# A change to a kernel

A Trainium2 kernel in Tile. Each change is traced through the code before it is run; then its result is given, and at the end why.

## The inputs

The reference program's inputs, by name, type and shape:

~~~text
x: float32 [3327, 256]
adj: float32 [3327, 3327]
L0_gnn_W1: float32 [64, 256]
L0_gnn_W2: float32 [64, 64]
L0_gnn_W3: float32 [64, 256]
L0_gnn_U1: float32 [2, 256, 256]
L0_gnn_U2: float32 [2, 256, 256]
L0_gnn_ln_g: float32 [256]
L0_gnn_ln_b: float32 [256]
L1_gnn_W_proj: float32 [256, 256]
L1_gnn_b_proj: float32 [256]
L1_gnn_W_gcn: float32 [256, 256]
L1_gnn_b_gcn: float32 [256]
L2_gnn_W: float32 [256, 256]
L2_gnn_a: float32 [512]
L3_gnn_W: float32 [256, 256]
L3_gnn_a: float32 [512, 1]
~~~

## The kernel

This version passes the check below. Parts that the changes do not touch are left out, as marked.

~~~python
import math
from contextlib import ExitStack
import concourse.bass as bass
import concourse.tile as tile
from concourse import bass_isa, mybir
from concourse.masks import make_identity
from concourse._compat import with_exitstack
F32 = mybir.dt.float32
BF16 = mybir.dt.bfloat16
I32 = mybir.dt.int32
U8 = mybir.dt.uint8
I8 = mybir.dt.int8
# ... lines 13 to 17 left out
P = 128
N = 3327
NT = 26
NP = NT * P
LAST = N - (NT - 1) * P
D = 256
DA = 64
XW = D + 2
HB = NT // 2
QB = [range(0, 7), range(7, 14), range(14, 20), range(20, 26)]
SUB = 1664
ROUNDS = 5
ON_ACT = [2, 1, 1, 2, 1]
JB = 4
FG = 3
# ... lines 33 to 43 left out
GROUP = 3
# ... lines 45 to 72 left out
):
# ... lines 74 to 77 left out
    dram = ctx.enter_context(tc.tile_pool(name="dram", bufs=1, space=DRAM))
# ... lines 79 to 102 left out
        st = small.tile([P, 6], F32, name="bn_st")
# ... lines 104 to 135 left out
        nc.vector.scalar_tensor_tensor(val, eq, t, val, ALU.mult, ALU.add, accum_out=accum)
    zz_d = dram.tile([NP, D], F32, name="zz_d")
    xf_d = dram.tile([NP, D], F32, name="xf_d")
    xf2_d = dram.tile([NP, D], F32, name="xf2_d")
    def layer0_general(l0):
        wp = l0.enter_context(tc.tile_pool(name="l0w", bufs=1))
# ... lines 142 to 145 left out
        tp = l0.enter_context(tc.tile_pool(name="l0t", bufs=2))
        sp = l0.enter_context(tc.tile_pool(name="l0s", bufs=2))
# ... lines 148 to 154 left out
        u1s = wp.tile([P, 2, 2, D], F32, name="u1s")
        u2s = wp.tile([P, 2, 2, D], F32, name="u2s")
# ... lines 157 to 160 left out
        kt = wp.tile([P, NP], F32, name="kt")
        def x_tile(name):
            return xp.tile([P, NT, XW], F32, tag="x", name=name)
        h = x_tile("h0")
# ... lines 165 to 169 left out
        for it in range(NT):
# ... lines 171 to 178 left out
        for it in range(NT):
# ... lines 180 to 182 left out
        def neighbours(s, it, xf):
            acc = ps_bufs["pool"].tile([P, XW], F32, tag="acc", name="acc")
            w = XW if s == 0 else D
            for hb in range(2):
                blk = ap_.tile([P, HB, P], F32, tag="blk", name="blk")
                nc.sync.dma_start(blk, adj_t[it, :, hb * HB : (hb + 1) * HB, :])
                if it // HB == hb:
                    nc.gpsimd.tensor_tensor(blk[:, it % HB, :], blk[:, it % HB, :], ident, ALU.add)
                for j in range(HB):
                    jc = hb * HB + j
                    nc.tensor.matmul(
                        acc[:, :w], blk[:, j, :], xf[:, jc, :w], start=(jc == 0), stop=(jc == NT - 1)
                    )
            if s == 0:
                nc.vector.reciprocal(rr[:, it : it + 1], acc[:, D : D + 1])
            row = tp.tile([P, D], F32, tag="xf_row", name="xf_row")
            nc.scalar.mul(row, acc[:, :D], rr[:, it : it + 1])
            if s == 0:
                nc.sync.dma_start(xf_d[it * P : (it + 1) * P, :], row)
            return row_t(row, tp, "xft", GROUP + 1)
        def probabilities(s, it, xa):
# ... lines 204 to 215 left out
            for c0, cw in CHUNKS:
                pl = ps_big()
# ... lines 218 to 229 left out
        def nucleus(ps_, on_act, between):
# ... lines 231 to 236 left out
            base = sp.tile([P, GROUP], F32, tag="base", name="base")
# ... lines 238 to 254 left out
            def take(c):
# ... lines 256 to 305 left out
        xa, xf = h, h
        groups = [list(range(i, min(i + GROUP, NT))) for i in range(0, NT, GROUP)]
        for s in range(2):
            xa_next = x_tile("xa1") if s == 0 else None
            if s == 1:
                xf = x_tile("xf1")
                nc.sync.dma_start(xf[:, :, :D], xf_d.rearrange("(t p) d -> p t d", p=P))
            for tiles in groups:
# ... lines 314 to 321 left out
                for i, it in enumerate(tiles):
# ... lines 323 to 325 left out
                        base = tp.tile([P, D], F32, tag="base", name="base_row")
                        nc.sync.dma_start(base, zz_d[it * P : (it + 1) * P, :])
                    norm = keep_nucleus(ps_[i], t[:, i : i + 1])
# ... lines 329 to 348 left out
            xa = xa_next
    def layers123_general(g):
        psum = g.enter_context(tc.tile_pool(name="psum_g", bufs=1, space=PSUM))
        ps_bufs.update(pool=psum, big=2, small=2)
        res = g.enter_context(tc.tile_pool(name="res", bufs=1))
# ... lines 354 to 358 left out
        wps = load_kxn(w_proj, "wps", res)
        wgs = load_kxn(w_gcn, "wgs", res)
        g_b = bcast_row(ln_g, D, "g_b", res)
        b_b = bcast_row(ln_b, D, "b_b", res)
        bp = res.tile([P, 2], F32, name="bp")
        nc.sync.dma_start(bp, b_proj.rearrange("(c p) -> p c", p=P))
        bg = bcast_row(b_gcn, D, "bg", res)
        def weights_of(w, a, name):
# ... lines 367 to 370 left out
            for c in range(2):
                for k in range(2):
                    junk = work.tile([P, D], F32, tag="junk_w", bufs=1, name="junk_w")
                    nc.vector.scalar_tensor_tensor(
                        junk, t[:, c, :D], 1.0, ab[:, k * D : (k + 1) * D], ALU.mult, ALU.mult,
                        accum_out=t[:, c, D + k : D + k + 1],
# ... lines 377 to 401 left out
        for span in spans:
# ... lines 403 to 410 left out
        for span in spans:
# ... lines 412 to 424 left out
            for k, it in enumerate(span):
                ht = normed_t(xs[:, it, :], mv1, rstd, k)
                ps = ps_small()
                for m in range(2):
                    for c in range(2):
                        nc.tensor.matmul(
                            ps[:, m * P : (m + 1) * P], wps[:, c, m * P : (m + 1) * P], ht[:, c, :],
# ... lines 432 to 434 left out
                for m in range(2):
                    nc.scalar.activation(h2[:, m, :], ps[:, m * P : (m + 1) * P], AF.Tanh, bias=bp[:, m : m + 1])
                ps = ps_small()
                for c in range(2):
                    nc.tensor.matmul(ps[:, :D], h2[:, c, :], wgs[:, c, :], start=(c == 0), stop=(c == 1))
                nc.scalar.copy(gw[:, it, :D], ps[:, :D])
# ... lines 441 to 445 left out
        def load_adj_rows(pool, it, **kw):
            t = pool.tile([P, NP], F32, tag="adj", name="adj_rows", **kw)
# ... lines 448 to 453 left out
        with tc.tile_pool(name="l1g", bufs=2) as lg, tc.tile_pool(name="l1g1", bufs=1) as lg1:
            for it in range(NT):
                ar = load_adj_rows(lg, it)
                fl = lg1.tile([P, NP], F32, tag="fl", name="fl")
# ... lines 458 to 467 left out
                junk = lg1.tile([P, NP], BF16, tag="junk", name="junk")
                nc.vector.memset(t, 2.0**-126)
                for r in range(30):
# ... lines 471 to 478 left out
                    nc.vector.tensor_scalar(junk, fl, cand, None, ALU.is_ge, ALU.add, accum_out=cnt)
                    nc.vector.scalar_tensor_tensor(cnt, cnt, float(TOP_K), cand, ALU.is_ge, ALU.mult)
                    nc.vector.tensor_tensor(t, t, cnt, ALU.max)
                def ties(val):
                    above = small.tile([P, 1], F32, name="above")
                    nc.vector.tensor_scalar(junk, val, t, None, ALU.is_gt, ALU.add, accum_out=above)
# ... lines 485 to 487 left out
                eq = lg1.tile([P, NP], BF16, tag="eq", name="eq")
                cs = lg1.tile([P, NP], F32, tag="cs", name="cs")
# ... lines 490 to 493 left out
        def attention(xin, w, eye, finish):
# ... lines 495 to 497 left out
            for span in spans:
                mv = stats_tile("mv_a")
                for k, it in enumerate(span):
                    stats_of(mv[:, k, :], xin[:, it, :])
                rstd = rstd_of(mv, "rstd_a", len(span))
                for k, it in enumerate(span):
# ... lines 504 to 509 left out
                    nc.scalar.copy(wh[:, it, :D], ps[:, :D])
                    nc.vector.tensor_copy(sd[:, it, :], ps[:, D : D + 2])
            with tc.tile_pool(name="att", bufs=2) as at, tc.tile_pool(name="att1", bufs=1) as at1:
                dk = at1.tile([P, NP], F32, name="dk")
                for quad in QUADS:
                    pb = ps_big()
                    for k, jc in enumerate(quad):
                        nc.tensor.transpose(
                            pb[:, k * P : (k + 1) * P], sd[:, jc, 1:2].to_broadcast([P, P]), ident
                        )
                    nc.scalar.copy(dk[:, quad[0] * P : (quad[-1] + 1) * P], pb[:, : len(quad) * P])
# ... lines 521 to 526 left out
                if not eye:
# ... lines 528 to 537 left out
                    nc.scalar.copy(whsum, ps[:, :D])
                def rows_ahead(span):
                    n = len(span)
                    top = at.tile([P, 4], F32, tag="top", name="top")
                    for k, it in enumerate(span):
                        pos = at.tile([P, NP], U8, tag="pos", name="pos_rows")
                        nc.sync.dma_start(pos, pos_d[it])
                        junk = at.tile([P, NP], BF16, tag="junk", bufs=1, name="junk")
                        nc.vector.tensor_tensor_reduce(
                            junk[:, :N], pos[:, :N], dk[:, :N], 1.0, 0.0, ALU.mult, ALU.max,
                            accum_out=top[:, k : k + 1],
                        )
                    nc.vector.tensor_scalar(top[:, :n], top[:, :n], low, None, ALU.add)
                    s, d = (sd[:, span[0] : span[-1] + 1, q] for q in range(2))
# ... lines 552 to 562 left out
                    for q in range(2):
# ... lines 564 to 568 left out
                        nc.scalar.copy(out_[:, q, : n * P], pb[:, : n * P])
                    return out_
                sb = rows_ahead(spans[0])
                for i, span in enumerate(spans):
                    n = len(span)
# ... lines 574 to 576 left out
                    for j0 in range(0, NT, JB):
                        nj = min(JB, NT - j0)
                        blk = at.tile([P, 4, JB, P], F32, tag="blk", bufs=3, name="blk_a")
                        nc.sync.dma_start(
                            blk[:, :n, :nj, :],
                            adj_t[span[0] : span[-1] + 1, :, j0 : j0 + nj, :].rearrange("t p j i -> p t j i"),
                        )
                        for j in range(nj):
                            jc = j0 + j
                            if eye and jc in span:
                                k = jc - span[0]
                                nc.vector.tensor_tensor(blk[:, k, j, :], blk[:, k, j, :], ident, ALU.max)
                            e1 = at.tile([P, 4 * P], F32, tag="e1", bufs=3, name="e1")
                            e2 = at.tile([P, 4 * P], F32, tag="e2", bufs=3, name="e2")
                            nc.scalar.activation(e1[:, :m], sb[:, 0, :m], AF.Exp, bias=sd[:, jc, 1:2])
                            nc.scalar.activation(e2[:, :m], sb[:, 1, :m], AF.Exp, bias=d2[:, jc : jc + 1])
                            nc.vector.tensor_tensor(e1[:, :m], e1[:, :m], e2[:, :m], ALU.max)
                            e1v = e1.rearrange("p (t i) -> p t i", t=4)[:, :n, :]
# ... lines 595 to 597 left out
                            for k in range(n):
                                nc.tensor.matmul(
                                    pos_[k], e1[:, k * P : (k + 1) * P], wh[:, jc, :],
                                    start=(jc == 0), stop=(jc == NT - 1),
                                )
                        if j0 == 2 * JB and i + 1 < len(spans):
                            sb_next = rows_ahead(spans[i + 1])
                    for k, it in enumerate(span):
# ... lines 606 to 636 left out
    pos_d = dram.tile([NT, P, NP], U8, name="pos_d")
    sign_d = dram.tile([NT, P, NT, P], I8, name="sign_d")
    spans = [list(range(i, min(i + 4, NT))) for i in range(0, NT, 4)]
    minus_half = const.tile([P, 1], F32, name="minus_half")
    nc.vector.memset(minus_half, -0.5)
    def layers(fast):
# ... lines 643 to 645 left out
        big = fast.enter_context(tc.tile_pool(name="big", bufs=1, reuse_waits="tile"))
        psf = fast.enter_context(tc.tile_pool(name="psum_f", bufs=1, space=PSUM))
        def ps_wide():
            return psf.tile([P, 2 * 512], F32, tag="wide", bufs=2, name="ps_wide")
        def ps_acc():
            return psf.tile([P, 512], F32, tag="acc", name="ps_acc0")
# ... lines 652 to 655 left out
        def slot(tag, shape, name, dtype=F32):
            return big.tile(shape, dtype, tag=tag, name=name)
        def nodes(tags, w, name):
            ts = [slot(tag, [P, HB, w], f"{name}_{n}") for n, tag in enumerate(tags)]
            return lambda it: ts[it // HB][:, it % HB, :]
# ... lines 661 to 675 left out
        def layer0(wp, mp, ap_, tp, sp):
            def turned(src, tag, bufs):
                t = tp.tile([P, 2, P], F32, tag=tag, bufs=bufs, name=tag)
                transposed(src, t.rearrange("p c r -> p (c r)"))
                return t
            q_d = dram.tile([2, NT, DA, P], F32, name="q_d")
            wkq = wp.tile([P, 2, 2, P], F32, name="wkq")
            for f in range(2):
                nc.sync.dma_start(
                    wkq[:, f, :, f * DA : (f + 1) * DA], w3t.rearrange("(c p) n -> p c n", p=P)
                )
            w12 = ap_.tile([P, 7 * P], F32, tag="blk", name="w12")
            nc.sync.dma_start(w12[:DA, :D], w1)
            nc.sync.dma_start(w12[:DA, D : D + DA], w2t)
            for c in range(2):
                ps = ps_row()
                nc.tensor.matmul(
                    ps[:, :DA], w12[:DA, c * P : (c + 1) * P], w12[:DA, D : D + DA], start=True, stop=True
                )
                for f in range(2):
                    nc.scalar.copy(wkq[:, f, c, (1 - f) * DA : (2 - f) * DA], ps[:, :DA])
# ... lines 697 to 699 left out
            shares = wp.tile([P, 4, FG], F32, name="shares")
            for n, share in enumerate((TOP_P - 3e-5, TOP_P - 3.1e-5, TOP_P, 1.0 - TOP_P)):
                nc.vector.memset(shares[:, n, :], share)
            rr = wp.tile([P, NT], F32, name="rr")
            kt = slot("kt", [P, 2, NP // 2], "keys")
            below = slot("bl", [P, NP], "below")
            junk = mp.tile([P, NP], I8, name="junk_a")
            def e_slot(k):
                return slot(f"e{k}", [P, NP], f"e{k}")
            def u_tiles(s):
                pair = []
                for u, name in ((u1t, "u1s"), (u2t, "u2s")):
                    t = wp.tile([P, 2, D], F32, tag=name, name=name)
                    nc.sync.dma_start(t, u[s].rearrange("(c p) n -> p c n", p=P))
                    pair.append(t)
                return pair
            def keys_of(xt, s, it):
                ps = ps_row()
                f, i = divmod(it, HB)
                for c in range(2):
# ... lines 720 to 734 stand in the diff
                    stats_of(mv[:, k, :], h(it)[:, :D])
                nc.vector.tensor_scalar(mv[:, :n, 1], mv[:, :n, 1], EPS, None, ALU.add)
                nc.scalar.activation(mv[:, :n, 1], mv[:, :n, 1], AF.Sqrt)
                nc.vector.reciprocal(mv[:, :n, 1], mv[:, :n, 1])
                for k, it in enumerate(span):
                    row = h(it)[:, :D]
# ... lines 741 to 749 stand in the diff
                    n = len(chunks)
                    blk = ap_.tile([P, 7, P], F32, tag="blk", name="blk")
                    nc.sync.dma_start(blk[:, :n, :], adj_t[it, :, chunks[0] : chunks[0] + n, :])
                    if s == 0:
                        sg = tp.tile([P, 7, P], I8, tag="sg", bufs=1, name="sg")
                        nc.scalar.activation(sg[:, :n, :], blk[:, :n, :], AF.Sign)
                        nc.sync.dma_start(sign_d[it, :, chunks[0] : chunks[0] + n, :], sg[:, :n, :])
                    if it in chunks:
                        j = it - chunks[0]
                        nc.gpsimd.tensor_tensor(blk[:, j, :], blk[:, j, :], ident, ALU.add)
                    for j, jc in enumerate(chunks):
                        nc.tensor.matmul(
                            acc[:, :w], blk[:, j, :], xf(jc)[:, :w], start=(jc == 0), stop=(jc == NT - 1)
                        )
                    yield
                yield
                if s == 0:
                    nc.vector.reciprocal(rr[:, it : it + 1], acc[:, D : D + 1])
# ... lines 768 to 775 stand in the diff
                    base = tp.tile([P, D], F32, tag="base", bufs=1, name="base_row")
                    nc.sync.dma_start(base, zz_d[it * P : (it + 1) * P, :])
                xf_in = tp.tile([P, D], F32, tag="xf_in", name="xf_in")
                nc.sync.dma_start(xf_in, (xf_d, xf2_d)[s][it * P : (it + 1) * P, :])
                po = ps_out0()[:, :D]
                def products(wt, j0, m):
                    for k in range(m):
                        jc = j0 + k
                        nc.tensor.matmul(
                            po, wt[:, k * P : (k + 1) * P], xa(jc)[:, :D], start=(jc == 0), stop=(jc == NT - 1)
                        )
                ready = None
                for j0 in range(0, NT, 8):
                    m = min(8, NT - j0)
                    pt = ps_wide()
                    for k in range(m):
                        jc = j0 + k
                        nc.tensor.transpose(pt[:, k * P : (k + 1) * P], e[:, jc * P : (jc + 1) * P], ident)
                    wt = tp.tile([P, 8 * P], F32, tag="wt", name="wt")
                    nc.scalar.copy(wt[:, : m * P], pt[:, : m * P])
                    if ready:
# ... lines 797 to 802 stand in the diff
                else:
                    row = tp.tile([P, D], F32, tag="xa_row", bufs=1, name="xa_row")
                nc.scalar.mul(row, po, norm)
                yield
# ... lines 807 to 812 stand in the diff
                        nc.tensor.matmul(
                            pz[:, :D], lhs[:, cc, :], u[:, cc, :],
                            start=(n == 0 and cc == 0), stop=(n == 1 and cc == 1),
# ... lines 816 to 828 stand in the diff
                    return sp.tile([P, n, FG], F32, tag=name, name=name)
                T = slice(tiles[0], tiles[-1] + 1)
# ... lines 831 to 858 stand in the diff
                                pl[:, f * 512 : f * 512 + cw], q[f * DA : (f + 1) * DA, :],
# ... lines 860 to 872 stand in the diff
                v = sm("v", 8)
                V = v[:, :, G]
                c, aim, want = v[:, 3, G], v[:, 4, G], v[:, 6, G]
                x2, l1 = sm("x2", 4), sm("l1", 4)
                nc.vector.tensor_tensor(V[:, 0::2], Z.unsqueeze(1).to_broadcast([P, 4, g]), shares[:, :, G], ALU.mult)
                nc.vector.reciprocal(rz, Z)
                nc.vector.tensor_scalar(lz, Z.bitcast(I32), 1.0 / LOG, -127 / LOG * ONE - math.log(N), ALU.mult, ALU.add)
# ... lines 880 to 888 left out
                for i in range(g):
                    nc.vector.scalar_tensor_tensor(
                        below[:, :SUB], es[i][:, :SUB], v[:, 3, i : i + 1], es[i][:, :SUB],
                        ALU.is_lt, ALU.mult, accum_out=bq[:, i : i + 1],
                    )
                    if i < PARTS - 2:
                        yield
                for i in range(g, PARTS - 2):
                    yield
                nc.vector.scalar_tensor_tensor(x2[:, 0, G], bq, N / SUB, rz, ALU.mult, ALU.mult)
                nc.vector.scalar_tensor_tensor(x2[:, 1, G], c, ALPHA, rz, ALU.mult, ALU.mult)
                nc.vector.tensor_scalar(x2[:, 1, G], x2[:, 1, G], 1.0 - TOP_P, None, ALU.add)
                nc.vector.tensor_scalar(x2[:, 0:2, G], x2[:, 0:2, G], 1e-3, 0.8, ALU.max, ALU.min)
                nc.vector.tensor_scalar(x2[:, 2:4, G], x2[:, 0:2, G], -1.0, 1.0, ALU.mult, ALU.add)
                nc.vector.tensor_copy(l1[:, :, G], x2[:, :, G].bitcast(I32))
# ... lines 904 to 909 left out
                yield
                st = sm("st", 4)
                m, d = sm("m", 2), sm("d", 2)
                minus, ga, sa = sm("minus"), sm("ga"), sm("sa")
                nc.gpsimd.memset(st[:, 1, G], 0.0)
                nc.gpsimd.memset(st[:, 3, G], 3.0)
                for r in range(ROUNDS):
                    on_act = list(range(g - ON_ACT[r], g)) if g > 1 else []
# ... lines 918 to 925 stand in the diff
                        for i, n in on_act2[part : part + 1]:
                            nc.scalar.activation(
                                junk, es[i], (AF.Relu, AF.Sign)[n], bias=minus[:, 0, i : i + 1],
                                accum_out=(ga, sa)[n][:, 0, i : i + 1],
                            )
                        for i in on_dve[part : part + 1]:
                            nc.vector.scalar_tensor_tensor(
                                below, es[i], v[:, 3, i : i + 1], es[i], ALU.is_ge, ALU.mult,
                                accum_out=v[:, 1, i : i + 1],
                            )
                        yield
                    if on_act:
                        nc.vector.scalar_tensor_tensor(sa[:, 0, A], sa[:, 0, A], float(NP), v[:, 3, A], ALU.add, ALU.mult)
# ... lines 939 to 952 left out
                    al = ALPHA if r < ROUNDS - 1 else ALPHA_LAST
# ... lines 954 to 959 left out
                w9, run9, kept8 = (sp.tile([P, FG, n], F32, tag=q, name=q) for q, n in (("w9", 9), ("run9", 9), ("kept8", 8)))
                norm = sm("norm")[:, 0, G]
                for i, it in enumerate(tiles):
                    e = es[i]
                    b = slice(i, i + 1)
                    nc.vector.scalar_tensor_tensor(
                        below, e, v[:, 3, b], e, ALU.is_lt, ALU.mult, accum_out=bel[:, b]
                    )
                    nc.vector.max(w9[:, i, 1:9], below)
                    yield
                    nc.vector.tensor_tensor(w9[:, i, 0:1], want[:, b], bel[:, b], ALU.subtract)
                    nc.vector.tensor_tensor_scan(run9[:, i], starts, w9[:, i], 0.0, ALU.mult, ALU.add)
                    nc.vector.scalar_tensor_tensor(
                        kept8[:, i], run9[:, i, 0:8], 0.0, w9[:, i, 1:9], ALU.is_lt, ALU.mult, accum_out=tot8[:, b]
                    )
                    nc.vector.scalar_tensor_tensor(kept8[:, i], kept8[:, i], 0.0, kept8[:, i], ALU.is_equal, ALU.max)
                    nc.vector.tensor_reduce(least[:, b], kept8[:, i], AX.X, ALU.min)
                    nc.vector.scalar_tensor_tensor(e, e, least[:, b], e, ALU.is_ge, ALU.mult, accum_out=kept[:, b])
                    nc.vector.reciprocal(norm[:, b], kept[:, b])
# ... lines 979 to 995 stand in the diff
                    running.sort(key=lambda r: not r[1])
# ... lines 997 to 1027 stand in the diff
                for t, w in ((wps, w_proj), (wgs, w_gcn)):
                    nc.sync.dma_start(t, w.rearrange("(c p) n -> p c n", p=P))
                for t, v in ((g_b, ln_g), (b_b, ln_b)):
                    nc.sync.dma_start(t, bass.AP(tensor=v.tensor, offset=v.offset, ap=[[0, P], [1, D]]))
                nc.sync.dma_start(bp, b_proj.rearrange("(c p) -> p c", p=P))
                xs_ = nodes(("e2", "e3"), D, "xs")
# ... lines 1034 to 1042 stand in the diff
                hz, ht, h2 = (temps[:, it % 4, n, :] for n in range(3))
                nc.sync.dma_start(hz, zz_d[it * P : (it + 1) * P, :])
                scaled_by(hz, hz, norm_of(hz, sp, "mv_z"))
                nc.gpsimd.tensor_tensor(hz, hz, g_b, ALU.mult)
                nc.gpsimd.tensor_tensor(xs_(it), xs_(it), b_b, ALU.add)
                yield
                nc.vector.tensor_tensor(xs_(it), xs_(it), hz, ALU.add)
                scaled_by(hz, xs_(it), norm_of(xs_(it), sp, "mv_1"))
                transposed(hz, ht, relu=True)
                yield
                ps = ps_row()
                for m in range(2):
                    for c in range(2):
                        nc.tensor.matmul(
                            ps[:, m * P : (m + 1) * P], wps[:, c, m * P : (m + 1) * P],
                            ht[:, c * P : (c + 1) * P], start=(c == 0), stop=(c == 1),
                        )
                for m in range(2):
                    nc.scalar.activation(
                        h2[:, m * P : (m + 1) * P], ps[:, m * P : (m + 1) * P], AF.Tanh, bias=bp[:, m : m + 1]
                    )
                yield
                ps = ps_row()
                for c in range(2):
                    nc.tensor.matmul(
                        ps[:, :D], h2[:, c * P : (c + 1) * P], wgs[:, c, :], start=(c == 0), stop=(c == 1)
# ... lines 1069 to 1087 stand in the diff
            ap_ = l0.enter_context(tc.tile_pool(name="f0adj", bufs=3, reuse_waits="tile"))
            tp = l0.enter_context(tc.tile_pool(name="f0t", bufs=2, reuse_waits="tile"))
            sp = l0.enter_context(tc.tile_pool(name="f0s", bufs=3, reuse_waits="tile"))
            xs, gw = layer0(wp, mp, ap_, tp, sp)
        late = fast.enter_context(tc.tile_pool(name="late", bufs=1, reuse_waits="tile"))
        def weights_of(w, a, name):
            t = late.tile([P, 2, D + 2], F32, name=name)
# ... lines 1095 to 1097 left out
            for c in range(2):
                for k in range(2):
                    junk = late.tile([P, D], F32, tag="fin_a", bufs=2, name="junk_w")
                    nc.vector.scalar_tensor_tensor(
                        junk, t[:, c, :D], 1.0, ab[:, k * D : (k + 1) * D], ALU.mult, ALU.mult,
                        accum_out=t[:, c, D + k : D + k + 1],
# ... lines 1104 to 1113 left out
        pos_first = slot("kt", [P, 4, NP], "pos_first", U8)
        class Entry:
            def __init__(self, name, w, wh, dk_tag, eye):
# ... lines 1117 to 1119 left out
                self.dk = slot(dk_tag, [P, NP], f"dk{name}")
                self.tops = late.tile([P, 4, len(spans)], F32, name=f"tops{name}")
# ... lines 1122 to 1136 left out
            def tile_in(self, it, src):
# ... lines 1138 to 1149 left out
                nc.scalar.copy(wh, ps[:, : D + 2])
# ... lines 1151 to 1158 left out
            def spread(self, i):
                quad = spans[i]
                cols = slice(quad[0] * P, (quad[-1] + 1) * P)
                pb = ps_spread()
                for k, jc in enumerate(quad):
                    nc.tensor.transpose(
                        pb[:, k * P : (k + 1) * P], self.d2[:, jc, 1:2].to_broadcast([P, P]), ident
                    )
                nc.scalar.copy(self.dk[:, cols], pb[:, : len(quad) * P])
                for k in range(len(spans[0])):
                    junk = late.tile([P, 512], BF16, tag="junk_f", bufs=2, name="junk_f")
                    nc.vector.tensor_tensor_reduce(
                        junk[:, : len(quad) * P], pos_first[:, k, cols], self.dk[:, cols],
                        1.0, 0.0, ALU.mult, ALU.max, accum_out=self.tops[:, k, i : i + 1],
# ... lines 1173 to 1178 left out
        ends = [span[-1] for span in spans]
        places = [slot(f"e{4 + n}", [P, 2, HB * P], f"blk1_{n}") for n in range(2)]
        entry2 = Entry("2", w2l, nodes(("a0", "a1"), D + 2, "wh2"), "bl", True)
        with tc.tile_pool(name="l1", bufs=2, reuse_waits="tile") as l1:
            po2 = None
            for it in range(NT):
# ... lines 1185 to 1187 left out
                for hb in range(2):
                    filt = places[hb][:, it % 2, :]
                    nc.sync.dma_start(
                        filt, adj_t[it, :, hb * HB : (hb + 1) * HB, :].rearrange("p j i -> p (j i)")
# ... lines 1192 to 1194 left out
                    for j in range(HB):
                        jc = hb * HB + j
                        nc.tensor.matmul(
                            po, filt[:, j * P : (j + 1) * P], gw(jc), start=(jc == 0), stop=(jc == NT - 1)
                        )
                ar = slot(f"e{it % 2}", [P, NP], "adj_rows")
# ... lines 1201 to 1205 left out
                pos = pos_first[:, it, :] if it in spans[0] else l1.tile([P, NP], U8, tag="pos", name="pos")
                nc.vector.tensor_scalar(
                    pos[:, :N], ar[:, :N], 0.0, None, ALU.is_gt, ALU.add, accum_out=counts[:, it : it + 1]
# ... lines 1209 to 1215 left out
                if it in ends:
                    entry2.spread(ends.index(it))
        att = fast.enter_context(tc.tile_pool(name="att", bufs=1, reuse_waits="tile"))
        e0, e4, e5 = (slot(f"e{k}", [P, NP], f"places{k}") for k in (0, 4, 5))
        exps = [e0[:, 1024 * k : 1024 * (k + 1)] for k in range(3)]
        exps2 = [t[:, :1024] for t in (e4, e5)]
        exps, exps2 = ([t.rearrange("p (t j i) -> p t j i", t=4, j=2) for t in ts] for ts in (exps, exps2))
        sbs = [e5[:, 1024 * k : 1024 * (k + 1)].rearrange("p (q m) -> p q m", q=2) for k in (1, 2)]
        junk = e4[:, 1024 : 1024 + NP // 2].bitcast(BF16)
        count = [0, 0]
        def attention(entry, finish, following=None):
            wh, sd, d2, eye = entry.wh, entry.sd, entry.d2, entry.eye
            todo = []
            def scores_of(span, top):
                n = len(span)
                nc.vector.tensor_scalar(top[:, :n], top[:, :n], entry.low, None, ALU.add)
                s, d = (sd[:, span[0] : span[-1] + 1, q] for q in range(2))
# ... lines 1233 to 1244 left out
                for q in range(2):
# ... lines 1246 to 1250 left out
                    nc.scalar.copy(out_[:, q, : n * P], pb[:, : n * P])
                return out_
            top = late.tile([P, 4], F32, tag="top", bufs=2, name="top")
            nc.vector.tensor_reduce(top, entry.tops, AX.X, ALU.max)
            sb = scores_of(spans[0], top)
            for i, span in enumerate(spans):
                n = len(span)
                m = n * P
                ahead = spans[i + 1] if i + 1 < len(spans) else []
# ... lines 1260 to 1263 left out
                if not eye:
                    pb = ps_spread()
                    for k, it in enumerate(span):
# ... lines 1267 to 1269 left out
                    alone = slot(f"a{i % 2}", [P, 4 * P], "alone")
                    nc.scalar.copy(alone[:, :m], pb[:, :m])
                for b, j0 in enumerate(range(0, NT, JB)):
                    nj = min(JB, NT - j0)
                    blk = att.tile([P, 4 * JB * P + NP], I8, tag="blk", bufs=4, name="blk_s")
                    signs = blk[:, : 4 * JB * P].rearrange("p (t j i) -> p t j i", t=4, j=JB)
                    nc.sync.dma_start(
                        signs[:, :n, :nj, :],
                        sign_d[span[0] : span[-1] + 1, :, j0 : j0 + nj, :].rearrange("t p j i -> p t j i"),
                    )
                    for j in range(0, nj, 2):
                        jc = j0 + j
                        for q in range(2):
                            if eye and jc + q in span:
                                own = signs[:, jc + q - span[0], j + q, :]
                                nc.vector.tensor_tensor(own, own, ident, ALU.max)
                        e1, e2 = exps[count[1] % 3][:, :n], exps2[count[1] % 2][:, :n]
                        count[1] += 1
                        for q in range(2):
                            nc.scalar.activation(e1[:, :, q, :], s0, AF.Exp, bias=sd[:, jc + q, 1:2])
                            nc.scalar.activation(e2[:, :, q, :], s1, AF.Exp, bias=d2[:, jc + q, 0:1])
                        nc.vector.tensor_tensor(e1, e1, e2, ALU.max)
                        nc.vector.scalar_tensor_tensor(
                            e1, signs[:, :n, j : j + 2, :], 0.0, e1, ALU.is_gt, ALU.min
                        )
                        for q in range(2):
                            for k in range(n):
                                nc.tensor.matmul(
                                    pos_[k], e1[:, k, q, :], wh(jc + q)[:, : D + 1],
                                    start=(jc + q == 0), stop=(eye and jc + q == NT - 1),
                                )
                    if 1 <= b <= len(ahead):
                        pos = blk[:, 4 * JB * P :].bitcast(U8)
                        nc.sync.dma_start(pos, pos_d[ahead[b - 1]])
                        nc.vector.tensor_tensor_reduce(
                            junk[:, :N], pos[:, :N], entry.dk[:, :N], 1.0, 0.0, ALU.mult, ALU.max,
                            accum_out=top[:, b - 1 : b],
# ... lines 1307 to 1309 left out
                    if b > 1 and todo:
                        todo.pop(0)()
                for k, it in enumerate(span):
                    if not eye:
                        nc.tensor.matmul(
                            pos_[k], alone[:, k * P : (k + 1) * P], entry.part, start=False, stop=True
# ... lines 1316 to 1320 left out
                if following is not None:
                    todo += [lambda it=it: following.tile_in(it, xn(it)) for it in span]
                    todo.append(lambda i=i: following.spread(i))
            for work in todo:
                work()
        entry3 = Entry("3", w3l, nodes(("h0", "h1"), D + 2, "wh3"), "e1", False)
# ... lines 1327 to 1354 left out
        nc.vector.tensor_scalar(valid, ident[:, LAST : LAST + 1], -1.0, 1.0, ALU.mult, ALU.add)
# ... lines 1356 to 1377 left out
):
    import numpy as np
    import concourse.bacc as bacc
    from concourse.bass_utils import run_bass_kernel_spmd
# ... lines 1382 to 1408 left out
    for name, a in arrays.items():
        a = np.ascontiguousarray(a)
        ins[f"in_{name}"] = a
        aps.append(nc.dram_tensor(f"in_{name}", a.shape, mybir.dt.from_np(a.dtype), kind="ExternalInput").ap())
    aps.append(nc.dram_tensor("out_x", (N, D), F32, kind="ExternalOutput").ap())
# ... lines 1414 to 1416 left out
~~~

## The check

Each version is built for the chip and then run in the instruction-level simulator with its race detector on. The run must end, and the outputs must be finite and agree with the reference within bounds. A version can fail by a data race, a semaphore race, a deadlock, NaN or inf, wrong values, a read of memory that it has not written, or a refusal by the build. The simulator fills memory that was never written with NaN and refuses most reads of bytes that still belong to an earlier tile. Tile gives a tile its slot at its first write; tiles of one tag take their slots in the order in which the code first writes them, while other ready work may be reordered; a deadlock over slots is found when the kernel is built.

## Change 1, to the kernel above

~~~diff
--- before.py
+++ after.py
@@ -720,15 +720,22 @@
                     nc.tensor.matmul(ps[:, :P], wkq[:, f, c, :], xt[:, c, :], start=(c == 0), stop=(c == 1))
                 b, o = f * DA, (1 - f) * DA
                 nc.scalar.copy(kt[b : b + DA, s, i * P : (i + 1) * P], ps[b : b + DA, :P])
+                if it == NT - 1:
+                    c = i * P + LAST
+                    nc.scalar.copy(kt[b : b + DA, s, c : c + P - LAST], kt[b : b + DA, s, 2 * c - i * P - P : c])
                 qs = tp.tile([P, P], F32, tag="qs", name="qs")
                 nc.scalar.copy(qs[o : o + DA, :], ps[o : o + DA, :P])
                 nc.sync.dma_start(q_d[s, it], qs[o : o + DA, :])
+            gone = {n: [set(), set()] for n in ("keyed", "asked", "read", "summed")}
+            gone["near"] = [0, 0]
+            made = {"x2": None, "us": [None, None], "entry": None}
+            spans_h = [list(range(f * HB + k, min(f * HB + k + 4, f * HB + HB))) for f in range(2) for k in range(0, HB, 4)]
             h = nodes(("h0", "h1"), XW, "h")
             nc.gpsimd.memset(h(NT - 1), 0.0)
             for it in range(NT):
                 for a, b in rows_to_load(it):
                     nc.sync.dma_start(h(it)[a:b, :D], x[it * P + a : it * P + b])
-            for span in spans:
+            for span in [spans_h[k] for n in range(4) for k in (n, n + 4)]:
                 n = len(span)
                 mv = sp.tile([P, 4, 2], F32, tag="mv0", name="mv0")
                 for k, it in enumerate(span):
@@ -741,9 +748,12 @@
                     scaled_by(row, row, mv[:, k, :])
                     nc.scalar.activation(row, row, AF.Relu)
                     keys_of(turned(row, "xt", 2), 0, it)
+                    gone["keyed"][0].add(it)
             for it in range(NT):
                 nc.gpsimd.memset(h(it)[:, D:], 1.0)
             def neighbours(s, it, xf):
+                if s:
+                    yield from until(lambda: made["x2"])
                 acc = ps_acc()
                 w = XW if s == 0 else D
                 for chunks in QB:
@@ -768,8 +778,9 @@
                 row = tp.tile([P, D], F32, tag="xf_row", name="xf_row")
                 nc.scalar.mul(row, acc[:, :D], rr[:, it : it + 1])
                 nc.sync.dma_start((xf_d, xf2_d)[s][it * P : (it + 1) * P, :], row)
+                gone["near"][s] += 1
                 yield
-            def weighted(s, it, e, norm, xa, xa_next, us):
+            def weighted(s, it, e, norm, xa, xa_next):
                 if s == 0:
                     base = h(it)[:, :D]
                 else:
@@ -797,6 +808,7 @@
                         products(*ready)
                     ready = wt, j0, m
                     yield
+                gone["read"][s].add(it)
                 products(*ready)
                 if s == 0:
                     row = xa_next(it)[:, :D]
@@ -807,6 +819,8 @@
                 xt = turned(row, "xt", 2)
                 xft = turned(xf_in, "xft", 2)
                 yield
+                yield from until(lambda: made["us"][s])
+                us = made["us"][s]
                 pz = ps_row()
                 for n, (lhs, u) in enumerate(((xft, us[0]), (xt, us[1]))):
                     for cc in range(2):
@@ -816,13 +830,15 @@
                         )
                 if s == 0:
                     keys_of(xt, 1, it)
+                    gone["keyed"][1].add(it)
                 yield
                 zrow = tp.tile([P, D], F32, tag="zrow", bufs=1, name="zrow")
                 nc.vector.tensor_tensor(zrow, pz[:, :D], base, ALU.add)
                 nc.sync.dma_start(zz_d[it * P : (it + 1) * P, :], zrow)
+                gone["summed"][s].add(it)
                 yield
             PARTS = 4
-            def group(s, tiles, xa, xf, xa_next, us, slots, products_of, also):
+            def group(s, tiles, xa, xf, xa_next, slots, near, also):
                 g = len(tiles)
                 es = []
                 def sm(name, n=1):
@@ -831,28 +847,36 @@
                 short, end, Z, bel, tot8, least, kept = (left[:, s, n, T] for n in range(7))
                 nm = sm("nm")
                 def evicted(e, pl, c0, cw, n, mx):
-                    parts = [(slice(0, 2), cw, n)] if cw == 512 else [(0, cw, n), (1, cw - 1, n + 1)]
-                    for f, w, k in parts:
-                        nc.vector.tensor_scalar(
-                            e.rearrange("p (f c) -> p f c", f=2)[:, f, c0 : c0 + w],
-                            pl.rearrange("p (f c) -> p f c", f=2)[:, f, :w],
-                            1.0, None, ALU.mult, ALU.max, accum_out=mx[:, k : k + 1],
-                        )
-                def scaled(i, e, mx):
+                    nc.vector.tensor_scalar(
+                        e.rearrange("p (f c) -> p f c", f=2)[:, :, c0 : c0 + cw],
+                        pl.rearrange("p (f c) -> p f c", f=2)[:, :, :cw],
+                        1.0, None, ALU.mult, ALU.max, accum_out=mx[:, n : n + 1],
+                    )
+                def scaled(i, mx):
+                    e = es[i]
                     nc.vector.tensor_reduce(nm[:, 0, i : i + 1], mx, AX.X, ALU.max, negate=True)
                     nc.scalar.activation(
                         e[:, :N], e[:, :N], AF.Exp, bias=nm[:, 0, i : i + 1], accum_out=Z[:, i : i + 1]
                     )
                     nc.gpsimd.memset(e[:, N:], 0.0)
-                last = None
+                last, mx = [], None
                 for i, it in enumerate(tiles):
-                    q = tp.tile([P, P], F32, tag="q", name="q")
-                    for f in range(2):
-                        nc.sync.dma_start(q[f * DA : (f + 1) * DA, :], q_d[s, it])
-                    e = slots(it)
-                    es.append(e)
-                    mx = sp.tile([P, 5], F32, tag="mx", name="mx")
                     for n, (c0, cw) in enumerate(HALF_CHUNKS):
+                        keys = {h * HB + k // P for h in range(2) for k in range(c0, c0 + cw, P)}
+                        if n == 0:
+                            keys = keys | {it}
+                        ready = lambda: keys <= gone["keyed"][s] and (n or slots(s, it, False))
+                        if not ready():
+                            if last:
+                                evicted(*last.pop())
+                            yield from until(ready)
+                        if n == 0:
+                            q = tp.tile([P, P], F32, tag="q", name="q")
+                            for f in range(2):
+                                nc.sync.dma_start(q[f * DA : (f + 1) * DA, :], q_d[s, it])
+                            e = slots(s, it, True)
+                            es.append(e)
+                            before, mx = mx, sp.tile([P, 4], F32, tag="mx", name="mx")
                         pl = ps_wide()
                         for f in range(2):
                             nc.tensor.matmul(
@@ -860,13 +884,14 @@
                                 kt[f * DA : (f + 1) * DA, s, c0 : c0 + cw], start=True, stop=True,
                             )
                         if last:
-                            evicted(*last)
+                            evicted(*last.pop())
                         if i and n == 0:
-                            scaled(i - 1, es[i - 1], last[-1])
-                        last = e, pl, c0, cw, n, mx
+                            scaled(i - 1, before)
+                        last.append((e, pl, c0, cw, n, mx))
                         yield True
-                evicted(*last)
-                scaled(g - 1, es[g - 1], last[-1])
+                    gone["asked"][s].add(it)
+                evicted(*last.pop())
+                scaled(g - 1, mx)
                 yield
                 G = slice(0, g)
                 lz, k, gr, u0, bq, rz, a = (sm(n)[:, 0, G] for n in ("lz", "k", "gr", "u0", "bq", "rz", "a"))
@@ -918,8 +943,7 @@
                     A = slice(on_act[0], g) if on_act else None
                     if on_act:
                         nc.scalar.mul(minus[:, 0, A], v[:, 3, A], -1.0)
-                    if r >= ROUNDS - len(products_of):
-                        also.append(neighbours(s, products_of[r - ROUNDS + len(products_of)], xf))
+                    also += [neighbours(s, it, xf) for it in near[r * len(near) // ROUNDS : (r + 1) * len(near) // ROUNDS]]
                     on_act2 = [(i, n) for i in on_act for n in range(2)]
                     on_dve = [i for i in range(g) if i not in on_act]
                     for part in range(PARTS):
@@ -979,17 +1003,21 @@
                     nc.gpsimd.tensor_copy(left[:, s, 0:2, it], run9[:, i, 0:9:8])
                     yield
                     yield
-                    also.append(weighted(s, it, e, norm[:, b], xa, xa_next, us))
+                    also.append(weighted(s, it, e, norm[:, b], xa, xa_next))
                     yield
-            def overlapped(makers, apart, later=(), when=None):
+            def until(test):
+                while not test():
+                    yield
+            def overlapped(begun):
                 running, also, tick = [], [], 0
-                makers = list(makers)
-                waiting = dict(enumerate(later))
-                while makers or running or also or waiting:
-                    for k in [k for k in waiting if when(k) <= tick]:
-                        also.append(waiting.pop(k))
-                    if makers and tick % apart == 0:
-                        running.append((makers.pop(0)(also), True))
+                begun = sorted(begun, key=lambda b: b[0])
+                while begun or running or also:
+                    while begun and begun[0][0] <= tick:
+                        is_group, maker = begun.pop(0)[1:]
+                        if is_group:
+                            running.append((maker(also), True))
+                        else:
+                            also.append(maker())
                     for gen in list(also):
                         if next(gen, "end") == "end":
                             also.remove(gen)
@@ -997,31 +1025,66 @@
                     steps = [(gen, next(gen, "end")) for gen, _ in running]
                     running = [r for r in steps if r[1] != "end"]
                     tick += 1
-            groups = [list(range(i, min(i + FG, NT))) for i in range(0, NT, FG)]
+                    assert tick < 5000
+            def cut(first):
+                ends = [0, *first]
+                while NT - ends[-1] > FG:
+                    ends.append(ends[-1] + FG)
+                if NT - ends[-1] > 1:
+                    ends.append(NT - 1)
+                ends.append(NT)
+                return [list(range(a, b)) for a, b in zip(ends, ends[1:])]
+            groups = [cut([1]), cut([2])]
             xa1 = nodes(("a0", "a1"), D, "xa1")
-            us0 = u_tiles(0)
-            overlapped(
-                [
-                    lambda also, t=t: group(0, t, h, h, xa1, us0, lambda it: e_slot(it % 6), t, also)
-                    for t in groups
-                ],
-                7 * PARTS,
-            )
-            xf = []
-            for f in range(2):
-                t = slot(f"e{2 + f}", [P, HB, D], f"xf{f}")
-                nc.sync.dma_start(t, xf_d[f * HB * P : (f + 1) * HB * P, :].rearrange("(t p) d -> p t d", p=P))
-                xf.append(t)
-            us1 = u_tiles(1)
-            def slots(it):
+            made["us"][0] = u_tiles(0)
+            def slots(s, it, take):
                 k = it % 6
-                return slot(f"h{k - 2}", [P, NP], f"e_h{k}") if k in (2, 3) else e_slot(k)
-            def products_of(t):
-                return [] if t is groups[-1] else t + groups[-1] if t is groups[-2] else t
-            made = []
+                if s == 0:
+                    if not take:
+                        return it < 6 or it - 6 in gone["read"][0]
+                    return e_slot(k)
+                tag = ("e4", "e5", "h0", "h1", "e0", "e1")[k]
+                if not take:
+                    if it >= 6:
+                        return it - 6 in gone["read"][1]
+                    if k in (2, 3):
+                        return len(gone["summed"][0]) == NT and gone["near"][0] == NT
+                    return NT - 4 + (0, 1, None, None, 2, 3)[k] in gone["read"][0]
+                return slot(tag, [P, NP], f"e_{tag}")
+            def second_x():
+                yield from until(lambda: gone["near"][0] == NT and {20, 21} <= gone["read"][0])
+                xf = []
+                for f in range(2):
+                    t = slot(f"e{2 + f}", [P, HB, D], f"xf{f}")
+                    nc.sync.dma_start(
+                        t, xf_d[f * HB * P : (f + 1) * HB * P, :].rearrange("(t p) d -> p t d", p=P)
+                    )
+                    xf.append(t)
+                made["x2"] = xf
+                yield from until(lambda: len(gone["summed"][0]) == NT)
+                made["us"][1] = u_tiles(1)
+            begun, tick = [], 0
+            for s in range(2):
+                if s:
+                    begun.append((tick - 7 * PARTS, False, second_x))
+                for n, t in enumerate(groups[s]):
+                    near = t
+                    if n == len(groups[s]) - 3:
+                        near = list(range(t[0], NT))
+                    elif n > len(groups[s]) - 3:
+                        near = []
+                    if s == 0:
+                        make = lambda also, t=t, near=near: group(0, t, h, h, xa1, slots, near, also)
+                    else:
+                        make = lambda also, t=t, near=near: group(
+                            1, t, xa1, lambda jc: made["x2"][jc // HB][:, jc % HB, :], None, slots, near, also
+                        )
+                    begun.append((tick, True, make))
+                    end = tick
+                    tick += 7 * PARTS * len(t) // FG
             def places():
-                if made:
-                    return made
+                if made["entry"]:
+                    return made["entry"]
                 w_1 = [ap_.tile([P, 7 * P], F32, tag="blk", name=f"w_1{n}") for n in range(3)]
                 wps, wgs = (t[:, : 2 * D].rearrange("p (c n) -> p c n", c=2) for t in w_1[:2])
                 g_b, b_b, bp = w_1[2][:, :D], w_1[2][:, D : 2 * D], w_1[2][:, 2 * D : 2 * D + 2]
@@ -1034,9 +1097,13 @@
                 gw_ = nodes(("h0", "h1"), D, "gw")
                 temps = slot("kt", [P, 4, 3, D], "temps")
                 nc.gpsimd.memset(xs_(NT - 1), 0.0)
-                made.extend((wps, wgs, g_b, b_b, bp, xs_, gw_, temps))
-                return made
+                made["entry"] = wps, wgs, g_b, b_b, bp, xs_, gw_, temps
+                return made["entry"]
             def entered(it):
+                yield from until(
+                    lambda: it in gone["summed"][1] and len(gone["asked"][1]) == NT and gone["near"][1] == NT
+                    and {NT - 4, NT - 5} <= gone["read"][1]
+                )
                 wps, wgs, g_b, b_b, bp, xs_, gw_, temps = places()
                 for a, b in rows_to_load(it):
                     nc.sync.dma_start(xs_(it)[a:b], x[it * P + a : it * P + b])
@@ -1069,19 +1136,9 @@
                     )
                 nc.scalar.copy(gw_(it), ps[:, :D])
                 yield
-            overlapped(
-                [
-                    lambda also, t=t: group(
-                        1, t, xa1, lambda jc: xf[jc // HB][:, jc % HB, :], None, us1, slots,
-                        products_of(t), also,
-                    )
-                    for t in groups
-                ],
-                7 * PARTS,
-                [entered(it) for it in range(NT)],
-                lambda it: 7 * PARTS * (len(groups) - 1) + (3 * PARTS + it if it < NT - 2 else 14 * PARTS),
-            )
-            return made[5:7]
+            begun += [(end - 7 + it, False, lambda it=it: entered(it)) for it in range(NT)]
+            overlapped(begun)
+            return made["entry"][5:7]
         with ExitStack() as l0:
             wp = l0.enter_context(tc.tile_pool(name="f0w", bufs=1, reuse_waits="tile"))
             mp = l0.enter_context(tc.tile_pool(name="f0m", bufs=1, reuse_waits="tile"))
~~~

### Trace

1. Hunks in order.
- `keys_of`: a new ScalarE copy inside `kt` for tile 25; the Python sets `gone` and `made`; `spans_h`.
- The entry loop runs over interleaved `spans_h`.
- `keyed[0]` is marked; `neighbours` for s=1 waits for `made["x2"]`.
- The `near` counter; `us` leaves the signature of `weighted`.
- `read[s]` is marked before the last `products`.
- `weighted` waits for `made["us"][s]`.
- `keyed[1]` and `summed` are marked; `group` takes `near`.
- `evicted` covers both halves at full width; `mx` goes from 5 to 4 columns; `q`, `e`, `mx` move inside the chunk loop behind `until(ready)`.
- `last` becomes a list; `asked` is marked.
- `neighbours` are spread over the rounds.
- `until`, and a new `overlapped` over one list `begun`.
- New groups, slot tags, `second_x`, and start ticks.
- `places` uses `made["entry"]`; `entered` gains a gate; both steps run in one `overlapped`.

2. New copy. it=25 gives f=1, i=12, b=64; LAST=127; c=1536+127=1663. The destination is `kt[64:128, s, 1663:1664]`. The source is 2·1663−1536−128=1662 to 1663, one column, written by the copy just above. Both operands are SBUF on partitions 64 to 127, and Tile orders the read after the write. A duplicate key leaves the row maximum unchanged.

3. `evicted`. HALF_CHUNKS is left out. The half width is 13·128=1664, and the old `mx` of 5 columns with `n + 1` fits four chunks, 512, 512, 512, 128, so n=0..3 fits 4 columns. `e` column 3327 now gets a value; `scaled` takes Exp over `[:N]` and `memset(e[:, N:], 0.0)` clears it. A two-bank PSUM read was already the cw=512 form.

4. `spans_h`: half 0 gives [0-3], [4-7], [8-11], [12]; half 1 gives [13-16], [17-20], [21-24], [25]. Eight spans, indices n and n+4, cover all 26 tiles with at most 4 each, which fits `mv`.

5. Groups. `cut([1])`: ends 0,1,4,…,22,25; 26−25=1 adds nothing; then 26. Groups are [0], [1-3], …, [19-21], [22-24], [25], ten in all. At n=7, near is 19..25; the slices r·7//5 give 1,1,2,1,2 tiles. `cut([2])`: 0,2,5,…,23, then 25, 26. Groups are [0,1], [2-4], …, [20-22], [23,24], [25], and at n=7 near is 20..25. Every tile gets one `neighbours` call per step.

6. Ticks. For s=0 the starts are 0, 9, 37, …, 177 (n=7), 205, 233. For s=1 they are 242, 260, 288, …, 428 (n=7), 456, 474; `end`=474. A group spends 4g ticks on logits, 1 after `scaled`, about 3 on the subsample, and 20 in rounds, so rounds start about 16 ticks after a start when g=3.

7. Do two `neighbours` share `acc` (tag "acc", bufs=1) at once? With two launched in the same round, the first writes acc A at tick T, then the second allocates acc B and writes it with `start=(jc == 0)` at the same tick. At T+1 the first issues its next chunk into A. The generator has 4 chunk yields, then one `yield`, then its readers at T+5. B's first write needs the slot released, and that needs all of A's matmuls and the `scalar.mul`. The order by tag only demands that A be first written before B, and other ready work may be reordered. A's later matmuls need `blk` tiles, which step 8 follows.

8. Tag "blk" in `ap_`, bufs=3. The write order with two streams is A0, B0, A1, B1, A2, B2, A3, B3. A0 takes slot 1, B0 slot 2, A1 slot 3. A0 is released after its matmuls, so B1 takes that slot. A1 is released and A2 takes it. B0 and B1 are now held, since their matmuls wait for acc B. A2 is released, and B2 is next in tag order, so it takes the third slot. All three slots hold B0, B1, B2. A3 must be first written after B2 and has no slot. Acc A cannot finish without A3, acc B cannot start without the release of A, and B0 to B2 are freed only by matmuls into B. The cycle is closed.

9. Is the case reached? For s=0, n=7, near has 7 entries; r=2 gives `near[2:4]`, tiles 21 and 22, added together to `also`. For s=0 there is no `until` in front, so both run in lockstep from the same tick, exactly as in step 8. r=4 gives `near[5:7]`, a second pair. The definition shown is `psf.tile([P, 512], F32, tag="acc", name="ps_acc0")` in a pool with bufs=1, so one slot.

10. A count against the passing code: there one `neighbours` began per round, 4 ticks apart, with 5 in the second-last group of s=1. Stream A issues its four `blk` loads at T to T+3 and B begins at T+4, so the blk order is A0..A3, B0..B3. A's readers come at T+5, after B's first write in code, but they need no slot that B holds. That spacing is what closes the cycle in the old code, and the paired launch removes it.

11. Step s=1 adds to this. `neighbours` for tiles 0 and 1 start from about tick 254, and `made["x2"]` needs `near[0] == NT` and reads of 20, 21, met near tick 225. They pass at their own ticks. At n=7 near has 6 entries, with slices 1,1,1,1,2, so tiles 24 and 25 pair in r=4.

12. Slot gates. For s=0, tiles 20..25 hold e2, e3, e4, e5, e0, e1. `second_x` takes e2, e3 after reads of 20, 21. For s=1, k=0,1,4,5 map to e4, e5, e0, e1 and wait for tiles 22, 23, 24, 25, which match. h0 and h1 wait for `summed[0]` and `near[0]`, the last readers of `h`. `read` is marked after the last transpose of `e`; the remaining `products` uses `wt`.

13. Python gates. Group [0,1] of s=1 needs `keyed[1]` for 25 at chunk 3, which comes from `weighted(0, 25)`; that needs only `us[0]` and `xf_d`, so it does not depend on s=1. `us[1]` follows `summed[0]`. `entered` waits for reads of 22 and 21, while h0, h1 in s=1 hold tiles 20 (k=2) and 21 (k=3); 20 is read before 21 in the same group. Tiles 22..25 use e0, e1, e4, e5, not e2, e3. These gates close, and the tick stays far below 5000.

14. `xf_in` for tile 25 in s=0 reads `xf_d` written near tick 215, before `weighted` near tick 265. In the stall path `evicted(*last.pop())` runs before the wait, and `scaled(i - 1, before)` follows with the right `mx`.

15. Weighing. The copy, shapes and gates close. The pairing of `neighbours` in step 9 gives a cycle between the single "acc" slot and the three "blk" slots, fixed by tag order and so independent of timing. Whether `reuse_waits="tile"` alters allocation, the Trainium skill does not say. The forecast is a deadlock over slots, found at the build.

Verdict before the run: it deadlocks (chance of passing: 17 in 100).

### Result

The version deadlocked.

~~~text
DeadlockException: Deadlock detected!
Tile u1s_6628 (needed by I-6629, InstDMACopy from kernel.py::713) is waiting for a slot of tag 'u1s' (without tag= or offset=, a tile's tag is its name) of pool 'f0w' (bufs=1); all of that tag's slots are held by u1s_661.
Tile u2s_6630 (needed by I-6631, InstDMACopy from kernel.py::713) is waiting for a slot of tag 'u2s' (without tag= or offset=, a tile's tag is its name) of pool 'f0w' (bufs=1); all of that tag's slots are held by u2s_663.
Tile base_row_7260 (needed by I-7261, InstDMACopy from kernel.py::788) is waiting for a slot of tag 'base' of pool 'f0t' (bufs=1); all of that tag's slots are held by base_row_7124.
Tile ps_acc0_5216 (needed by I-5222, InstMatmult from kernel.py::771) is waiting for a slot of tag 'acc' of pool 'psum_f' (bufs=1); all of that tag's slots are held by ps_acc0_5203.
Tile blk_5296 (needed by I-5297, InstDMACopy from kernel.py::762) is waiting for a slot of tag 'blk' (without tag= or offset=, a tile's tag is its name) of pool 'f0adj' (bufs=3); all of that tag's slots are held by blk_5217, blk_5259, blk_5285.
Tile xs_0_11655 (needed by I-11661, InstDMACopy from kernel.py::1109) is waiting for a slot of tag 'e2' of pool 'big' (bufs=1); all of that tag's slots are held by xf0_5971.
Tile q_6620 (needed by I-6621, InstDMACopy from kernel.py::876) is waiting for a slot of tag 'q' (without tag= or offset=, a tile's tag is its name) of pool 'f0t' (bufs=2); all of that tag's slots are held by q_6233, q_6608.
Tile st_7963 (needed by I-7969, InstMemset from kernel.py::939) is waiting for a slot of tag 'st' (without tag= or offset=, a tile's tag is its name) of pool 'f0s' (bufs=3); all of that tag's slots are held by st_6729, st_6820, st_7709.
Tile ps_wide_6613 (needed by I-6614, InstMatmult from kernel.py::882) is waiting for a slot of tag 'wide' of pool 'psum_f' (bufs=2); all of that tag's slots are held by ps_wide_6480, ps_wide_6602.
[cut]
~~~

## Trying a fix

Steps 8 and 9 found it: ps_acc0_5216 waits for "acc", held by ps_acc0_5203, while blk_5217, blk_5259 and blk_5285 fill "blk" before blk_5296. Groups can pair streams too, so `neighbours` itself must admit one at a time. `entered` needs similar admission: its gate releases several tiles onto one `it % 4`.

~~~diff
--- before.py
+++ after.py
@@ -729,5 +729,6 @@
             gone = {n: [set(), set()] for n in ("keyed", "asked", "read", "summed")}
             gone["near"] = [0, 0]
-            made = {"x2": None, "us": [None, None], "entry": None}
+            gone["gw"] = set()
+            made = {"x2": None, "us": [None, None], "entry": None, "acc": False}
             spans_h = [list(range(f * HB + k, min(f * HB + k + 4, f * HB + HB))) for f in range(2) for k in range(0, HB, 4)]
             h = nodes(("h0", "h1"), XW, "h")
@@ -755,4 +756,6 @@
                 if s:
                     yield from until(lambda: made["x2"])
+                yield from until(lambda: not made["acc"])
+                made["acc"] = True
                 acc = ps_acc()
                 w = XW if s == 0 else D
@@ -780,4 +783,5 @@
                 nc.sync.dma_start((xf_d, xf2_d)[s][it * P : (it + 1) * P, :], row)
                 gone["near"][s] += 1
+                made["acc"] = False
                 yield
             def weighted(s, it, e, norm, xa, xa_next):
@@ -1103,5 +1107,5 @@
                 yield from until(
                     lambda: it in gone["summed"][1] and len(gone["asked"][1]) == NT and gone["near"][1] == NT
-                    and {NT - 4, NT - 5} <= gone["read"][1]
+                    and {NT - 4, NT - 5} <= gone["read"][1] and (it < 4 or it - 4 in gone["gw"])
                 )
                 wps, wgs, g_b, b_b, bp, xs_, gw_, temps = places()
@@ -1136,4 +1140,5 @@
                     )
                 nc.scalar.copy(gw_(it), ps[:, :D])
+                gone["gw"].add(it)
                 yield
             begun += [(end - 7 + it, False, lambda it=it: entered(it)) for it in range(NT)]
~~~

Each "acc" tile is now read before the next is written in code, so "blk" cannot fill with a waiting stream ahead of the holder's last load. Seven queued streams end near tick 229, before `weighted` needs tiles 22 to 25. `entered` opens only after tick 478, with a dozen tiles waiting; the second gate keeps each `temps` place until its tile is done. Left-out lines, and other slot orders after the stalls, remain the risk. Chance of passing: 77 in 100.

The patched version passed the check.

The pass confirms that one stream at a time lets "acc" and "blk" drain; the patched version was not run on a chip. The patch cures the fault, but "must admit one at a time" is stricter than needed: it puts a stream's readers ahead of the next stream's loads in code, and admission after the last `QB` chunk, as in the old spacing, likely suffices. The `temps` gate was not tested alone. `weighted` still reads `xf_d` and `xf2_d` by tick margin, another place to gate.

## Why change 1 failed

A slot is freed only by the last use of its tile, and Tile keeps the order of first writes within a tag. So the loads of streams that wait for the only `acc` must leave a `blk` slot for the loads still to come of the stream that holds it: with three slots, at most two of theirs may stand ahead of its last load. The kernel before the change began one stream per round of four yields, so each stream's four `QB` loads came before the next stream's in code.

A second rule holds for `temps`: it is one tile, so reuse of a place through `it % 4` brings no new slot. Accesses keep code order, so in code `entered(it)` must have its last use of each part of the place before `entered(it + 4)` writes that part. The patch waits for the whole of `entered(it)`, which is enough.

On a chip. The build stops while the instructions are being ordered, so no program exists and nothing reaches a chip.

The trace in hindsight. Step 8 decided it, with step 9 showing that the case is reached.

Step 11 is false in "start from about tick 254". With two entries in `near`, the slices launch tiles 0 and 1 in rounds 2 and 4, so ticks 262 and 270 at the earliest, and later because that group first waits for `keyed[1]` of tile 25.

Step 10 is worded backwards in "That spacing is what closes the cycle in the old code": the spacing is what keeps the cycle from forming. Step 3 inferred HALF_CHUNKS, and the ticks counted inside a group in steps 6, 11 and 14 rest on left-out lines; the start ticks in step 6 follow from printed lines.

Step 13 did not examine `temps[:, it % 4, n, :]`, which several `entered` released on one tick would share, so "These gates close" there and "gates close" in step 15 claim too much. The patched version gates it, but no run showed that fault by itself. The doubt in step 15 is settled: `reuse_waits="tile"` did not prevent the cycle.

To carry over. When a change lets two generators that hold a single-slot accumulator start on the same tick, write out the interleaved order of their tiles in each shared tag. Check that the first stream's last load still finds a slot while the second stream's loaded tiles cannot be freed.
